# Four transformer layers of attention and routed expert feed-forward blocks

A Trainium2 kernel in raw Bass, and a series of changes to it. Each change is traced through the code, then its result is given.

The kernel carries a residual `x` of 1024 tokens by 256 columns in SBUF through four layers, each an attention step followed by an expert feed-forward step. SP issues the loads and stores, GpSimd splits weights into a rounded part `wh` and a remainder `wl`, the tensor engine multiplies both parts with `product3`, ScalarE rounds activations and takes `Exp`, and the vector engine normalises, gates and accumulates. Layer 0 scores are multiplied by the normalised `x`, masked and put through a softmax, while layers 1 to 3 use grouped heads with triple-buffered `qs`, `ks8` and `ks16`. Each engine runs its own stream, and named semaphores with counted waits order every hand-over. `Chain` gives the vector engine and GpSimd waits on their own earlier instructions.

## The inputs

The reference program's inputs, by name, type and shape:

~~~text
x: float32 [4, 256, 256]
ctx_512: float32 [4, 256, 64]
mask_SxS2_bk1: bool [256, 256]
mask_BxS2_bf0: bool [4, 256]
L0_xattn_Wq: float32 [64, 64]
L0_xattn_bq: float32 [64]
L0_xattn_Wk: float32 [64, 64]
L0_xattn_bk: float32 [64]
L0_ffn_classifier_w: float32 [12, 256]
L0_ffn_e_score_correction_bias: float32 [12]
L0_ffn_gate_w: float32 [8, 128, 256]
L0_ffn_up_w: float32 [8, 128, 256]
L0_ffn_down_w: float32 [8, 256, 128]
L1_ffn_gate_w: float32 [256, 8]
L1_ffn_up_w: float32 [256, 1024]
L1_ffn_down_w: float32 [1024, 256]
L1_ffn_expert_weight: float32 [256, 256]
L1_ffn_ln_gamma: float32 [256]
L1_ffn_ln_beta: float32 [256]
L2_xattn_q_norm_w: float32 [256]
L2_xattn_k_norm_w: float32 [64]
L2_xattn_w_out: float32 [256, 256]
L2_ffn_Wgate: float32 [32, 256]
L2_ffn_Wg: float32 [32, 256, 128]
L2_ffn_Wu: float32 [32, 256, 128]
L2_ffn_Wd: float32 [32, 128, 256]
L3_ffn_gate_w: float32 [8, 256]
L3_ffn_expert_w: float32 [8, 256, 256]
L3_ffn_expert_b: float32 [8, 256]
~~~

## The kernel

This version passes the check below. Parts that the changes do not touch are left out, as marked.

~~~python
from contextlib import ExitStack
import numpy as np
import concourse.bass as bass
from concourse import mybir
F32 = mybir.dt.float32
F32R = mybir.dt.float32r
BF16 = mybir.dt.bfloat16
I32 = mybir.dt.int32
U8 = mybir.dt.uint8
U32 = mybir.dt.uint32
ALU = mybir.AluOpType
ACT = mybir.ActivationFunctionType
AX_X = mybir.AxisListType.X
P = 128
B, S, H = 4, 256, 256
TOK = B * S
TILES = TOK // P
HALF = TOK // 2
CTX = 64
EPS = 1e-5
ROOT_GUESS = float(0x5F3759DF)
MASKED = -3.0e38
T_BANK = 2
MAX_BANK = 0
ST_BANK = 2
OT_BANK, SUM_BANK = 6, 7
G_BANK, U_BANK, W_BANK, LOGIT_BANK = 4, 5, 6, 7
ROUTED = (12, 8, 32, 8)
ROUTER_AT = (0, 12, 20, 52)
SENTINEL = -3.0e38
TAKEN = 3.0e38
class Chain:
    def __init__(self, eng, sem):
        self.eng, self.sem, self.n = eng, sem, 0
    def mark(self, ins):
        ins.then_inc(self.sem, 1)
        self.n += 1
    def join(self):
        self.eng.wait_ge(self.sem, self.n)
    def step(self, ins):
        self.mark(ins)
        self.join()
def product3(pe, out, parts, start, stop):
    ins = None
    for n, (Lh, Ll, Rh, Rl) in enumerate(parts):
        first, last = n == 0, n == len(parts) - 1
        pe.matmul(out, Lh, Rh, start=start and first, stop=False, skip_group_check=True)
        pe.matmul(out, Lh, Rl, start=False, stop=False, skip_group_check=True)
        ins = pe.matmul(out, Ll, Rh, start=False, stop=stop and last, skip_group_check=True)
    return ins
TURNS = ("f0", "a1", "f1", "a2", "o2", "f2", "a3", "f3")
def z_at(tag, n):
    return TILES * TURNS.index(tag) + n
def bank_at(tag, n):
    return 4 * TURNS.index(tag) + n
# ... lines 56 to 68 left out
    def buf(self, n):
        return (self.step0 + n) % 3
    def uses(self, n):
        return (self.step0 + n) // 3 + 1
def build(nc, a, out):
    ctx = ExitStack()
    with ctx:
        def sb(name, shape, dt=F32):
            return ctx.enter_context(nc.sbuf_tensor(name, list(shape), dt))
        sems = {}
        def sem(name):
            if name not in sems:
                sems[name] = ctx.enter_context(nc.semaphore(name))
            return sems[name]
        ps = ctx.enter_context(nc.psum_tensor("ps", [P, 8, 512], F32))
# ... lines 84 to 86 left out
        zl = sb("zl", [P, 2, TOK], F32R)
        ident = sb("ident", [P, P])
        identb = sb("identb", [P, P], BF16)
        mask_q = sb("mask_q", [P, 512], BF16)
        mask_k = sb("mask_k", [P, 512], BF16)
        sel8 = sb("sel8", [P, 18])
        sel16 = sb("sel16", [P, 34])
        cosr = sb("cosr", [P, 2, 16])
        sinr = sb("sinr", [P, 2, 16])
        qw = sb("qw", [P, H])
        kw = sb("kw", [P, CTX])
        ctxt = sb("ctxt", [P, TILES, CTX])
        kr = sb("kr", [P, TILES, CTX])
        v8 = sb("v8", [P, TILES, 8, 32])
        v16 = sb("v16", [P, TILES, 4, 32])
        ctxT = sb("ctxT", [CTX, TOK])
        wqk = sb("wqk", [CTX, 2, CTX])
        bqk = sb("bqk", [CTX, 2])
        m1 = sb("m1", [P, 2, S // 4], U32)
        m2 = sb("m2", [P, B, S // 4], U32)
        mask8 = sb("mask8", [P, TILES, S], U8)
        raw = sb("raw", [P, 2, 1024])
        wh = sb("wh", [P, 2, 1024], F32R)
        wl = sb("wl", [P, 2, 1024], F32R)
        router = sb("router", [P, 2, 60])
        router_h = sb("router_h", [P, 2, 60], F32R)
        router_l = sb("router_l", [P, 2, 60], F32R)
        dense = sb("dense", [P, 2, 2, H])
        dense_h = sb("dense_h", [P, 2, 2, H], F32R)
# ... lines 116 to 121 left out
        bias3l = sb("bias3l", [8, H], F32R)
        one = sb("one", [P, 1])
        ones2f = sb("ones2f", [2, P])
        ones2 = sb("ones2", [2, P], F32R)
        qs = sb("qs", [P, 3, 4096], F32R)
        ks8 = sb("ks8", [34, 3, 4 * S], F32R)
        ks16 = sb("ks16", [66, 3, 2 * S], F32R)
        e = sb("e", [P, 2, 2, 1024])
        ot = sb("ot", [P, 2, 512])
        mx = sb("mx", [P, 2, 32])
        mT = sb("mT", [32, 2, 2, P], F32R)
        att = sb("att", [P, 2, 2, 16 * 9 + 8])
        attr = sb("attr", [P, 2, 16])
        attn = sb("attn", [P, 2, P])
        ef = e[:, :, :, :].rearrange("p a b c -> p (a b c)")
        qf = qs[:, :, :].rearrange("p a b -> p (a b)")
        def pair_of(flat, at, rows=P, n=512):
            return flat[0:rows, at:at + 2 * n].rearrange("p (a b) -> p a b", a=2)
# ... lines 140 to 158 left out
        kst8 = nc.dram_tensor("kst8", [32, 8, TOK], F32).ap()
        kst16 = nc.dram_tensor("kst16", [64, 4, TOK], F32).ap()
        wsc = {L: nc.dram_tensor(f"wsc{L}", [ROUTED[L], 2, TOK], F32).ap() for L in (0, 2)}
        rh = [router_h[:, :, ROUTER_AT[L]:ROUTER_AT[L] + ROUTED[L]] for L in range(4)]
        rl = [router_l[:, :, ROUTER_AT[L]:ROUTER_AT[L] + ROUTED[L]] for L in range(4)]
        grouped = {1: Head(8, False, None)}
        grouped[2] = Head(16, True, grouped[1])
        grouped[3] = Head(8, False, grouped[2])
        NEXP = {0: 8, 1: 8, 2: 32}
        WCOLS = {0: 768, 1: 512, 2: 768}
        def units(hd):
            return range(hd.units + hd.KJ + 3)
        hi8, lo8 = hh[0:CTX, :, :].rearrange("p a b -> p (a b)"), hl[0:CTX, :, :].rearrange("p a b -> p (a b)")
        hi16, lo16 = wh[0:CTX, 0, :], wl[0:CTX, 0, :]
        a0q, a0k = ef[0:CTX, 2048:3072], ef[0:CTX, 3072:4096]
        a0s = ef[:, 0:2048].rearrange("p (t s) -> p t s", s=S)
        def b3(pair):
            return wrow[:, pair // 2, (pair % 2) * 512:(pair % 2 + 1) * 512]
        block = ctx.enter_context(nc.Block())
        @block.sync
        def _(sp):
            def load(dst, src, s):
                sp.dma_start(dst, src).then_inc(sem(s), 16)
            load(ctxT[:, :], a["ctxP"], "l_ctxT")
            load(ctxt[:, :, :], a["ctx"].rearrange("(t p) d -> p t d", p=P), "l_ctx")
            load(kw[:, :], a["kw"].partition_broadcast(P), "l_ctx")
            load(cosr[:, :, :], a["cos"], "l_ctx")
            load(sinr[:, :, :], a["sin"], "l_ctx")
            load(x[:, :, :], a["x"].rearrange("(t p) d -> p t d", p=P), "l_x")
            load(wqk[:, :, :], a["wqk"], "l_ctxT")
            load(bqk[:, :], a["bqk"], "l_ctxT")
            load(m1[:, :, :], a["m1"].rearrange("(t p) s -> p t s", p=P), "l_mask")
            load(m2[:, :, :], a["m2"].partition_broadcast(P), "l_mask")
            load(ident[:, :], a["ident"], "l_ident")
            load(identb[:, :], a["identb"], "l_ident")
            load(router[:, :, :], a["router"], "l_dense")
            load(dense[:, :, :, :], a["dense"], "l_dense")
            load(bias3[:, :], a["bias3"], "l_dense")
            load(bias0[:, :], a["bias0"].partition_broadcast(P), "l_rows")
            load(gamma[:, :], a["gamma"].partition_broadcast(P), "l_rows")
            load(beta[:, :], a["beta"].partition_broadcast(P), "l_rows")
            load(qw[:, :], a["qw"].partition_broadcast(P), "l_rows")
            load(mask_q[:, :], a["mask_q"], "l_att")
            load(mask_k[:, :], a["mask_k"], "l_att")
            load(sel8[:, :], a["sel8"], "l_att")
            load(sel16[:, :], a["sel16"], "l_att")
            sp.wait_ge(sem("k8_split"), 2)
            for part, src in enumerate((0, 0, 1, 1)):
                load(kst8[part * 8:part * 8 + 8, :, :], (hi8, lo8)[src].bitcast(F32), "k8_stored")
            sp.wait_ge(sem("k16_split"), 2)
            for part, src in enumerate((0, 0, 1, 1)):
                load(kst16[part * 16:part * 16 + 16, :, :], (hi16, lo16)[src].bitcast(F32), "k16_stored")
            def experts(L):
                pk = a[f"experts{L}"]
                def raw_load(pair, eb):
                    sp.dma_start(raw[:, eb, 0:WCOLS[L]], pk[2 * pair + eb, :, :]).then_inc(sem(f"f{L}_raw{eb}"), 16)
                def row_load(pair, eb):
                    sp.dma_start(wrow[:, eb, :].bitcast(F32), wsc[L][2 * pair + eb, :, :]).then_inc(sem(f"f{L}_row{eb}"), 16)
# ... lines 217 to 228 left out
                with sp.Fori(1, NEXP[L] // 2) as pair:
                    for eb in (0, 1):
                        sp.wait_ge(sem(f"f{L}_split{eb}"), pair)
                        raw_load(pair, eb)
                        if gated:
                            sp.wait_ge(sem(f"f{L}_spread"), pair * 4 + (2 * eb - 2))
                            row_load(pair, eb)
            def attention(L):
                hd, ks = grouped[L], (ks16 if grouped[L].causal else ks8)
                kst = kst16 if hd.causal else kst8
                sp.wait_ge(sem("lo_ready"), bank_at(f"a{L}", 4))
                if L == 1:
                    sp.wait_ge(sem("k8_stored"), 64)
                if L == 2:
                    sp.wait_ge(sem("k16_stored"), 64)
                sp.wait_ge(sem("minus_ones"), 2)
                def step_load(n):
                    b, j = divmod(n, 2)
# ... lines 247 to 249 left out
                    for part, src in enumerate((zh, zl, zh, zl)):
                        sp.dma_start(qs[part * hd.D:(part + 1) * hd.D, hd.buf(n), 0:hd.HJ * S].bitcast(F32),
                                     src[:, j, cols].bitcast(F32)).then_inc(sem(f"a_q{hd.buf(n)}"), 16)
                    sp.dma_start(ks[0:4 * hd.D, hd.buf(n), :].rearrange("r (k t) -> r k t", t=S).bitcast(F32),
                                 kst[:, j * hd.KJ:(j + 1) * hd.KJ, cols]).then_inc(sem(f"a_q{hd.buf(n)}"), 16)
                step_load(0)
                step_load(1)
# ... lines 257 to 279 left out
            for pair in range(4):
                if pair >= 2:
                    sp.wait_ge(sem(f"f3_split{pair % 2}"), pair // 2)
                sp.dma_start(raw[:, pair % 2, :], a["experts3"][pair]).then_inc(sem(f"f3_raw{pair % 2}"), 16)
            for t in range(TILES):
                sp.wait_ge(sem("f3_add"), 3 * TILES + t + 1)
                sp.dma_start(out[t * P:(t + 1) * P, :], x[:, t, :]).then_inc(sem("stored"), 16)
            sp.wait_ge(sem("stored"), 16 * TILES)
        @block.gpsimd
        def _(pool):
            c = Chain(pool, sem("pool_step"))
            c.mark(pool.memset(one[:, :], 1.0))
            c.mark(pool.memset(v8[:, :, :, :], 0.0))
            c.mark(pool.memset(v16[:, :, :, :], 0.0))
            c.join()
            c.mark(pool.memset(v8[:, :, :, 8:9], 1.0))
            c.mark(pool.memset(v16[:, :, :, 16:17], 1.0))
            c.join()
            pool.wait_ge(sem("l_ctx"), 64)
            pool.tensor_copy(v8[:, :, :, 0:8], ctxt[:, :, :].rearrange("p t (k d) -> p t k d", d=8)
                             ).then_inc(sem("v_ready"), 1)
            pool.tensor_copy(v16[:, :, :, 0:16], ctxt[:, :, :].rearrange("p t (k d) -> p t k d", d=16)
                             ).then_inc(sem("v_ready"), 1)
            pool.wait_ge(sem("l_dense"), 48)
            c.mark(pool.tensor_copy(router_h[:, :, :], router[:, :, :]))
            c.mark(pool.tensor_copy(dense_h[:, :, :, :], dense[:, :, :, :]))
            c.mark(pool.tensor_copy(bias3h[:, :], bias3[:, :]))
            c.join()
            pool.tensor_tensor(router_l[:, :, :], router[:, :, :], router_h[:, :, :].bitcast(F32),
                               ALU.subtract).then_inc(sem("dense_split"), 1)
            pool.tensor_tensor(dense_l[:, :, :, :], dense[:, :, :, :], dense_h[:, :, :, :].bitcast(F32),
                               ALU.subtract).then_inc(sem("dense_split"), 1)
            pool.tensor_tensor(bias3l[:, :], bias3[:, :], bias3h[:, :].bitcast(F32),
                               ALU.subtract).then_inc(sem("dense_split"), 1)
            def experts(L):
                cols = WCOLS[L]
                n_pair = NEXP[L] // 2
                if L == 0:
                    pool.wait_ge(sem("k16_stored"), 64)
                else:
                    pool.wait_ge(sem(f"f{L-1}_down"), 2 * NEXP[L - 1])
                def split(pair, eb, peeled):
                    pool.wait_ge(sem(f"f{L}_raw{eb}"), 16 * (pair + 1))
                    if not peeled:
                        pool.wait_ge(sem(f"f{L}_down"), pair * 4 + (2 * eb - 2))
                    pool.tensor_tensor(wh[:, eb, 0:cols], raw[:, eb, 0:cols], one[:, :].broadcast_to([P, cols]),
                                       ALU.mult).then_inc(sem(f"f{L}_hi{eb}"), 1)
                    pool.wait_ge(sem(f"f{L}_hi{eb}"), pair + 1)
                    pool.tensor_tensor(wl[:, eb, 0:cols], raw[:, eb, 0:cols], wh[:, eb, 0:cols].bitcast(F32),
                                       ALU.subtract).then_inc(sem(f"f{L}_split{eb}"), 1)
                split(0, 0, True)
                split(0, 1, True)
                with pool.Fori(1, n_pair) as pair:
                    split(pair, 0, False)
                    split(pair, 1, False)
            experts(0)
            experts(1)
            experts(2)
            pool.wait_ge(sem("f2_down"), 2 * NEXP[2])
            for pair in range(4):
                eb = pair % 2
                pool.wait_ge(sem(f"f3_raw{eb}"), 16 * (pair // 2 + 1))
                if pair >= 2:
                    pool.wait_ge(sem("f3_y"), 8 * (pair - 1))
                pool.tensor_copy(wh[:, eb, :], raw[:, eb, :]).then_inc(sem(f"f3_hi{eb}"), 1)
                pool.wait_ge(sem(f"f3_hi{eb}"), pair // 2 + 1)
                pool.tensor_tensor(wl[:, eb, :], raw[:, eb, :], wh[:, eb, :].bitcast(F32),
                                   ALU.subtract).then_inc(sem(f"f3_split{eb}"), 1)
        @block.tensor
        def _(pe):
            def turn(tag):
                for u in range(4):
                    hf, j = divmod(u, 2)
                    pe.wait_ge(sem("z_ready"), z_at(tag, 4 * hf + 4))
                    for q in range(4):
                        ins = pe.transpose(ps[:, T_BANK + u, q * P:(q + 1) * P],
                                           z[:, hf * 4 + q, j * P:(j + 1) * P], ident[:, :])
                    ins.then_inc(sem("turned"), 1)
            def attention0():
                pe.wait_ge(sem("l_ctxT"), 48)
                for m in (0, 1):
                    for hf in (0, 1):
                        pe.matmul(ps[0:CTX, 2 * m + hf, :], wqk[:, m, :], ctxT[:, hf * HALF:(hf + 1) * HALF],
                                  start=True, stop=True).then_inc(sem("a0_proj"), 1)
                pe.wait_ge(sem("l_ident"), 32)
                pe.wait_ge(sem("kr_ready"), 1)
                for t in range(TILES):
                    ins = pe.transpose(ps[0:CTX, 4 + t // 4, (t % 4) * P:(t % 4 + 1) * P],
                                       kr[:, t, :], ident[:, :])
                ins.then_inc(sem("kr_turned"), 1)
                pe.wait_ge(sem("a0_qk"), 4)
                pe.wait_ge(sem("k16_split"), 2)
                for t in range(TILES):
                    b = t // 2
                    ins = pe.matmul(ps[:, 4 + t // 2, (t % 2) * S:(t % 2 + 1) * S], a0q[:, t * P:(t + 1) * P],
                                    a0k[:, b * S:(b + 1) * S], start=True, stop=True)
                    if t % 2:
                        ins.then_inc(sem("a0_scores"), 1)
# ... lines 378 to 386 left out
            def experts(L):
                gated = L != 1
                n_pair = NEXP[L] // 2
                def up(eb, hf, bank, at, signal):
                    tok = slice(hf * HALF, (hf + 1) * HALF)
                    parts = [(wh[:, eb, at + k * P:at + (k + 1) * P], wl[:, eb, at + k * P:at + (k + 1) * P],
                              zh[:, k, tok], zl[:, k, tok]) for k in (0, 1)]
                    product3(pe, ps[:, bank, :], parts, True, True).then_inc(sem(signal), 1)
# ... lines 395 to 402 left out
                def pair_units(pair, first, last):
                    for eb in (0, 1):
                        pe.wait_ge(sem(f"f{L}_split{eb}"), pair + 1)
                        for hf in (0, 1):
                            k = 2 * eb + hf
# ... lines 408 to 433 left out
                def turn_weights(L):
                    E = ROUTED[L]
                    pe.wait_ge(sem(f"f{L}_w"), 1)
                    for t in range(TILES):
                        ins = pe.transpose(ps[0:E, W_BANK + t // 4, (t % 4) * P:(t % 4 + 1) * P],
                                           gw[:, t, 0:E], ident[:, :])
                    ins.then_inc(sem(f"f{L}_wturned"), 1)
                    pe.wait_ge(sem(f"f{L}_wlo"), 1)
# ... lines 442 to 456 left out
                for i in range(4):
                    if L == 1:
                        pe.wait_ge(sem("f1_moe_read"), i + 1)
                    for t in (2 * i, 2 * i + 1):
                        for hb in (0, 1):
                            ins = pe.transpose(ps[:, 4 + i, (t % 2) * H + hb * P:(t % 2) * H + (hb + 1) * P],
                                               acc[:, hb, t * P:(t + 1) * P], ident[:, :])
                    ins.then_inc(sem(f"f{L}_back"), 1)
            def attention(L):
                hd, ks = grouped[L], (ks16 if grouped[L].causal else ks8)
                D, KJ, R = hd.D, hd.KJ, hd.R
                v = v16 if hd.causal else v8
                sel = sel16 if hd.causal else sel8
                if L == 1:
                    pe.wait_ge(sem("l_att"), 64)
                    pe.wait_ge(sem("v_ready"), 2)
                def q_of(n, h0, h1, s0=0, s1=S, rows=R):
                    return qs[0:rows, hd.buf(n), 0:hd.HJ * S].rearrange("r (h s) -> r h s", s=S)[:, h0:h1, s0:s1]
                def k_of(n, k, t0, t1, rows=R):
                    return ks[0:rows, hd.buf(n), k * S + t0:k * S + t1]
                def max_chunk(U, c):
                    n, k = divmod(U, KJ)
                    C = U * hd.chunks + c
                    if C >= 2:
# ... lines 481 to 488 left out
                    elif c == 0:
                        for i in range(4):
                            h = 4 * k + i
                            pe.matmul(out[:, i * P:(i + 1) * P], q_of(n, h, h + 1, 0, P, 4 * D),
                                      k_of(n, k, 0, P, 4 * D), start=i == 0, stop=False, skip_group_check=True)
                        ins = pe.matmul(out, identb[:, :], mask_q[:, :], start=False, stop=True, skip_group_check=True)
                    else:
                        for i in (0, 1):
                            h = 4 * k + 2 * (c - 1) + i
                            pe.matmul(out[:, i * S:(i + 1) * S], q_of(n, h, h + 1, P, S, 4 * D),
                                      k_of(n, k, 0, S, 4 * D), start=i == 0, stop=False, skip_group_check=True)
                        ins = pe.matmul(out.rearrange("p (h t) -> p h t", t=S)[:, :, P:S], identb[:, :],
                                        mask_q[:, 0:S], start=False, stop=True, skip_group_check=True)
                    ins.then_inc(sem("a_rows"), 1)
                def scores(U, tt):
# ... lines 504 to 554 left out
                def turn_max(n, gathered):
                    pe.wait_ge(sem("a_max"), hd.chunk0 + (n + 1) * KJ * hd.chunks)
                    if gathered:
                        pe.wait_ge(sem("a_att"), hd.unit0 + gathered)
                    pe.transpose(ps[0:2 * hd.HJ, SUM_BANK, 384:512],
                                 mx[:, n % 2, 0:2 * hd.HJ], ident[:, :]).then_inc(sem("a_mt"), 1)
                for s in units(hd):
                    mU, sU, vU, gU = s, s - KJ - 1, s - KJ - 2, s - KJ - 3
# ... lines 563 to 597 left out
            def experts3():
                for pair in range(4):
                    eb = pair % 2
                    pe.wait_ge(sem(f"f3_split{eb}"), pair // 2 + 1)
                    if pair == 0:
                        pe.wait_ge(sem("bias3_ready"), 32)
                    for t in range(TILES):
                        n = pair * TILES + t
                        if n >= 4:
                            pe.wait_ge(sem("f3_add"), n - 3)
                        tok = slice(t * P, (t + 1) * P)
                        o = ps[:, n % 4, :]
                        pe.matmul(o, ones2[:, :], b3(pair), start=True, stop=False, skip_group_check=True)
                        parts = [(zh[:, j, tok], zl[:, j, tok], wh[:, eb, j * 512:(j + 1) * 512],
                                  wl[:, eb, j * 512:(j + 1) * 512]) for j in (0, 1)]
                        product3(pe, o, parts, False, True).then_inc(sem("f3_y"), 1)
# ... lines 614 to 636 left out
            def split_hi(tag):
                for u in range(4):
                    hf, j = divmod(u, 2)
                    act.wait_ge(sem("turned"), bank_at(tag, u + 1))
                    act.copy(zh[:, j, hf * HALF:(hf + 1) * HALF], ps[:, T_BANK + u, :]).then_inc(sem("hi_ready"), 1)
            def attention0():
                act.wait_ge(sem("l_ctxT"), 48)
                for m, dst in ((0, a0q), (1, a0k)):
                    for hf in (0, 1):
                        act.wait_ge(sem("a0_proj"), 2 * m + hf + 1)
                        act.activation(dst[:, hf * HALF:(hf + 1) * HALF], ps[0:CTX, 2 * m + hf, :], ACT.Identity,
                                       bias=bqk[:, m:m + 1]).then_inc(sem("a0_qk"), 1)
                act.wait_ge(sem("kr_turned"), 1)
                act.copy(hi16.rearrange("p (a b) -> p a b", a=2), ps[0:CTX, 4:6, :]).then_inc(sem("k16_split"), 1)
                act.wait_ge(sem("a0_nmx"), 1)
                for t in range(TILES):
                    act.activation(a0s[:, t, :], a0s[:, t, :], ACT.Exp, bias=nmx[:, t:t + 1],
                                   accum_out=rsum[:, t:t + 1]).then_inc(sem("a0_exp"), 1)
            def gate(L):
                if L != 1:
                    act.wait_ge(sem(f"f{L}_gd"), 1)
                    act.activation(gp[:, :, 0:ROUTED[L]], gp[:, :, 0:ROUTED[L]], ACT.Exp).then_inc(sem(f"f{L}_ge"), 1)
# ... lines 659 to 722 left out
            def squares():
                act.wait_ge(sem("a2_q"), 8)
                for t in range(TILES):
                    act.activation(ef[:, 3072:3072 + H], z[:, t, :], ACT.Square,
                                   accum_out=rsum[:, t:t + 1]).then_inc(sem("a2_sq"), 1)
                    act.wait_ge(sem("a2_sq"), t + 1)
# ... lines 729 to 748 left out
        def _(dve):
            c = Chain(dve, sem("dve_step"))
            def inverse_root(v, scale):
# ... lines 752 to 754 left out
                for _ in range(3):
                    c.step(dve.tensor_tensor(root[:, :], rstd[:, :], rstd[:, :], ALU.mult))
                    c.step(dve.scalar_tensor_tensor(root[:, :], root[:, :], -0.5, var[:, :], ALU.mult, ALU.mult))
                    c.step(dve.scalar_tensor_tensor(rstd[:, :], root[:, :], 1.5, rstd[:, :], ALU.add, ALU.mult))
            def normalise(src, dst, signal=None, D=None):
                for t in range(TILES):
                    c.mark(dve.bn_stats(bst[:, t, :], src[:, t, :]))
                c.join()
                for t in range(TILES):
                    c.mark(dve.bn_aggr(mv[:, t, :], bst[:, t, :]))
                c.join()
                inverse_root(mv[:, :, 1], 1.0)
                for t in range(TILES):
                    o, i = dst[:, t, :], src[:, t, :]
                    if D:
                        o = o.rearrange("p (j d h) -> p j d h", j=2, d=D)
                        i = i.rearrange("p (j h d) -> p j d h", j=2, d=D)
                    ins = dve.tensor_scalar(o, i, mv[:, t, 0:1], rstd[:, t:t + 1],
                                            ALU.subtract, ALU.mult)
                    if signal:
                        ins.then_inc(sem(signal), 1)
                    else:
                        c.mark(ins)
            def split_lo(tag):
                for u in range(4):
                    hf, j = divmod(u, 2)
                    tok = slice(hf * HALF, (hf + 1) * HALF)
                    dve.wait_ge(sem("hi_ready"), bank_at(tag, u + 1))
                    dve.tensor_tensor(zl[:, j, tok], ps[:, T_BANK + u, :], zh[:, j, tok].bitcast(F32),
                                      ALU.subtract).then_inc(sem("lo_ready"), 1)
            def rotate(src, dst, tmp, J, heads):
# ... lines 786 to 788 left out
                for st in (0, 1):
                    cb = cosr[:, st:st + 1, :].rearrange("p (a b) d -> p a b d", a=1)
                    sb_ = sinr[:, st:st + 1, :].rearrange("p (a b) d -> p a b d", a=1)
                    for j in range(J):
                        c.mark(dve.tensor_tensor(o[:, :, st, j], q[:, :, st, j],
                                                 cb.broadcast_to([P, B, heads, 16]), ALU.mult))
                        for lo, hi in ((0, 8), (8, 0)):
                            c.mark(dve.tensor_tensor(w[:, :, :, lo:lo + 8], q[:, :, st, j, :, hi:hi + 8],
                                                     sb_[:, :, :, lo:lo + 8].broadcast_to([P, B, heads, 8]), ALU.mult))
                        c.join()
                        c.step(dve.tensor_tensor(o[:, :, st, j], o[:, :, st, j], w, ALU.add))
            def keys():
# ... lines 801 to 810 left out
                c.step(dve.tensor_tensor(kn, ctxt[:, :, :],
                                         rstd[:, :].rearrange("p (t o) -> p t o", o=1).broadcast_to([P, TILES, CTX]),
                                         ALU.mult))
                c.step(dve.tensor_tensor(kn, kn, kw[:, :].rearrange("p (o d) -> p o d", o=1)
                                         .broadcast_to([P, TILES, CTX]), ALU.mult))
                rotate(kn, kr[:, :, :], ef[:, 512:768], 1, 4)
                dve.tensor_copy(kn[:, 0:1, 0:1], kr[:, 0:1, 0:1]).then_inc(sem("kr_ready"), 1)
            def attention0():
                dve.memset(ks8[32:34, :, :].bitcast(F32), -1.0).then_inc(sem("minus_ones"), 1)
                dve.memset(ks16[64:66, :, :].bitcast(F32), -1.0).then_inc(sem("minus_ones"), 1)
                dve.memset(ones2f[:, :], 1.0).then_inc(sem("ones_f"), 1)
                dve.wait_ge(sem("ones_f"), 1)
                dve.tensor_copy(ones2[:, :], ones2f[:, :]).then_inc(sem("ones_ready"), 1)
                keys()
                dve.wait_ge(sem("l_x"), 16)
                normalise(x, z, "a0_z")
                dve.wait_ge(sem("l_mask"), 32)
                for b in range(B):
                    ins = dve.tensor_tensor(mask8[:, 2 * b:2 * b + 2, :], m1[:, :, :].bitcast(U8),
                                            m2[:, b:b + 1, :].bitcast(U8).broadcast_to([P, 2, S]), ALU.max)
                    c.mark(ins)
                dve.wait_ge(sem("k16_split"), 1)
                dve.tensor_tensor(lo16.rearrange("p (a b) -> p a b", a=2), ps[0:CTX, 4:6, :],
                                  hi16.rearrange("p (a b) -> p a b", a=2).bitcast(F32), ALU.subtract
                                  ).then_inc(sem("k16_split"), 1)
                hidden = attn[:, :, :].rearrange("p a b -> p (a b)")
                c.mark(dve.memset(hidden, MASKED))
                dve.wait_ge(sem("a0_z"), TILES)
                for i in range(4):
                    dve.wait_ge(sem("a0_scores"), i + 1)
                    c.mark(dve.scalar_tensor_tensor(a0s[:, 2 * i:2 * i + 2, :],
                                                    ps[:, 4 + i, :].rearrange("p (t s) -> p t s", s=S), CTX ** -0.5,
                                                    z[:, 2 * i:2 * i + 2, :], ALU.mult, ALU.mult))
                c.join()
                for t in range(TILES):
                    c.mark(dve.copy_predicated(a0s[:, t, :], mask8[:, t, :], hidden))
                c.join()
                c.step(dve.tensor_reduce(ga[:, :], a0s, AX_X, ALU.max))
                dve.tensor_scalar(nmx[:, :], ga[:, :], -1.0, None, ALU.mult).then_inc(sem("a0_nmx"), 1)
                for t in range(TILES):
                    dve.wait_ge(sem("a0_exp"), t + 1)
                    c.step(dve.reciprocal(gb[:, t:t + 1], rsum[:, t:t + 1]))
                    c.mark(dve.scalar_tensor_tensor(x[:, t, :], a0s[:, t, :], gb[:, t:t + 1], x[:, t, :],
                                                    ALU.mult, ALU.add))
                c.join()
            def choose(L, k, width):
                W = width + 8 - k
                for t in range(TILES):
                    c.mark(dve.max(g8[:, t, :], gs[:, t, 0:W]))
                c.join()
                if L == 3:
                    c.mark(dve.tensor_copy(ga[:, :], g8[:, :, 0]))
                c.step(dve.memset(g8[:, :, k:8], SENTINEL))
                for t in range(TILES):
                    c.mark(dve.match_replace(gr[:, t, 0:W], g8[:, t, :], gs[:, t, 0:W], TAKEN))
                c.join()
                c.step(dve.tensor_scalar(gr[:, :, 0:width], gr[:, :, 0:width], TAKEN, None, ALU.is_equal))
            def per_tile(v, n):
                return v[:, :].rearrange("p (t o) -> p t o", o=1).broadcast_to([P, TILES, n])
            def gate(L):
                E = ROUTED[L]
                dve.wait_ge(sem("logits"), L + 1)
                lg = ps[:, LOGIT_BANK, 0:TILES * E].rearrange("p (t e) -> p t e", e=E)
                p_ = gp[:, :, 0:E]
                if L == 1:
                    for t in range(TILES):
                        c.mark(dve.max(g8[:, t, :], lg[:, t, :]))
                    c.join()
                    c.step(dve.tensor_tensor(ga[:, :], g8[:, :, 0], g8[:, :, 1], ALU.add))
                    return
                if L == 3:
                    c.mark(dve.memset(gs[:, :, E:E + 6], SENTINEL))
                    c.step(dve.tensor_copy(gs[:, :, 0:E], lg))
                    choose(3, 2, E)
                    dve.tensor_tensor(p_, gs[:, :, 0:E], per_tile(ga, E), ALU.subtract).then_inc(sem("f3_gd"), 1)
                    dve.wait_ge(sem("f3_ge"), 1)
                    c.step(dve.tensor_tensor(gw[:, :, 0:E], gr[:, :, 0:E], p_, ALU.mult))
                    c.step(dve.tensor_reduce(ga[:, :], gw[:, :, 0:E], AX_X, ALU.add))
                    c.step(dve.reciprocal(gb[:, :], ga[:, :]))
                    c.step(dve.tensor_tensor(gw[:, :, 0:E], gw[:, :, 0:E], per_tile(gb, E), ALU.mult))
                    return
                c.step(dve.tensor_reduce(ga[:, :], lg, AX_X, ALU.max))
                dve.tensor_tensor(p_, lg, per_tile(ga, E), ALU.subtract).then_inc(sem(f"f{L}_gd"), 1)
                k = 2 if L == 0 else 4
                c.mark(dve.memset(gs[:, :, E:E + 8 - k], SENTINEL))
                dve.wait_ge(sem(f"f{L}_ge"), 1)
                c.step(dve.tensor_reduce(ga[:, :], p_, AX_X, ALU.add))
                c.step(dve.reciprocal(gb[:, :], ga[:, :]))
                if L == 0:
                    c.step(dve.tensor_tensor(p_, p_, per_tile(gb, E), ALU.mult))
                    dve.wait_ge(sem("l_rows"), 64)
                    c.step(dve.tensor_tensor(gs[:, :, 0:E], p_, bias0[:, :].rearrange("p (o e) -> p o e", o=1)
                                             .broadcast_to([P, TILES, E]), ALU.add))
                    choose(0, 2, E)
                    dve.scalar_tensor_tensor(gw[:, :, 0:E], gr[:, :, 0:E], 1.5, p_, ALU.mult, ALU.mult
                                             ).then_inc(sem("f0_w"), 1)
                else:
                    c.step(dve.tensor_tensor(gs[:, :, 0:E], p_, per_tile(gb, E), ALU.mult))
                    choose(2, 4, E)
                    dve.tensor_tensor(gw[:, :, 0:E], gr[:, :, 0:E], gs[:, :, 0:E], ALU.mult).then_inc(sem("f2_w"), 1)
            def experts(L):
# ... lines 912 to 937 left out
                if gated:
                    E = ROUTED[L]
# ... lines 940 to 980 left out
            def attention(L):
                hd = grouped[L]
                D, KJ, HJ, d1 = hd.D, hd.KJ, hd.HJ, hd.D + 1
                def maxima(U, ch):
                    n, k = divmod(U, KJ)
                    C = U * hd.chunks + ch
# ... lines 987 to 995 left out
                    dve.tensor_reduce(mx[:, n % 2, st * HJ + h0:st * HJ + h0 + 512 // w], bank.rearrange("p (h t) -> p h t", t=w),
                                      AX_X, ALU.max).then_inc(sem("a_max"), 1)
                def collect(U):
                    n, k = divmod(U, KJ)
                    dve.wait_ge(sem("a_sum"), hd.unit0 + U + 1)
                    dve.tensor_copy(att[:, n % 2, :, k * 4 * d1:(k + 1) * 4 * d1],
                                    ps[:, SUM_BANK, 0:8 * d1].rearrange("p (t q) -> p t q", t=2)
                                    ).then_inc(sem("a_att"), 1)
                def finish(n):
# ... lines 1005 to 1012 left out
                    if hd.causal:
                        dve.tensor_copy(z[:, 2 * b:2 * b + 2, cols], attn[:, :, :]).then_inc(sem("z_ready"), 1)
                    else:
                        c.step(dve.tensor_tensor(x[:, 2 * b:2 * b + 2, cols], x[:, 2 * b:2 * b + 2, cols],
# ... lines 1017 to 1035 left out
            def queries():
# ... lines 1037 to 1040 left out
                for t in range(TILES):
                    c.mark(dve.scalar_tensor_tensor(qn[:, t, :], z[:, t, :], rstd[:, t:t + 1], qw[:, :],
                                                    ALU.mult, ALU.mult))
                c.join()
                rotate(qn, z[:, :, :], ef[:, 2048:2560], 2, 8)
                for t in range(TILES):
                    dve.sem_inc(sem("z_ready"), 1)
            def project():
                for i in range(4):
                    dve.wait_ge(sem("o2_y"), i + 1)
                    o = x[:, 2 * i:2 * i + 2, :]
                    c.mark(dve.tensor_tensor(o, ps[:, (0, 1, 6, 7)[i], :].rearrange("p (t d) -> p t d", d=H), o,
                                             ALU.add))
                c.join()
            def experts3():
                for pair in range(4):
                    for t in range(TILES):
                        n = pair * TILES + t
                        dve.wait_ge(sem("f3_y"), n + 1)
                        for i in (0, 1):
                            ins = dve.scalar_tensor_tensor(x[:, t, :], ps[:, n % 4, i * H:(i + 1) * H],
                                                           gw[:, t, 2 * pair + i:2 * pair + i + 1], x[:, t, :],
                                                           ALU.mult, ALU.add)
                            if i == 0:
                                c.step(ins)
                            else:
                                ins.then_inc(sem("f3_add"), 1)
            attention0()
            normalise(x, z, "z_ready")
            split_lo("f0")
            gate(0)
            experts(0)
            normalise(x, z, "z_ready", 8)
            split_lo("a1")
            attention(1)
            normalise(x, z, "z_ready")
            split_lo("f1")
            gate(1)
# ... lines 1079 to 1087 left out
            experts(2)
            normalise(x, z, "z_ready", 8)
            split_lo("a3")
            attention(3)
            normalise(x, z, "z_ready")
            split_lo("f3")
            gate(3)
            experts3()
def constants():
    import ml_dtypes
    i = np.arange(P)
    hide = np.where(i[None, :] > i[:, None], -1e30, 0.0)
    inv = 1.0 / 10000.0 ** (np.arange(0, 16, 2, dtype=np.float32) / 16)
    angle = np.outer(np.arange(S, dtype=np.float32), inv.astype(np.float32)).astype(np.float32)
    angle = np.concatenate([angle, angle], -1)
    cos, sin = np.cos(angle), np.sin(angle)
    sin[:, :8] *= -1.0
    turn = lambda v: np.ascontiguousarray(v.reshape(2, P, 16).transpose(1, 0, 2)).astype(np.float32)
    sel = {}
    for d in (8, 16):
        s = np.zeros((P, 2, d + 1), np.float32)
        for cg in range(4):
            for r in range(d + 1):
                s[32 * cg + r, cg % 2, r] = 1.0
        sel[d] = s.reshape(P, 2 * (d + 1))
    return {
        "ident": np.eye(P, dtype=np.float32), "identb": np.eye(P).astype(ml_dtypes.bfloat16),
        "mask_q": np.tile(hide, (1, 4)).astype(ml_dtypes.bfloat16),
        "mask_k": np.tile(hide.T, (1, 4)).astype(ml_dtypes.bfloat16),
        "cos": turn(cos), "sin": turn(sin), "sel8": sel[8], "sel16": sel[16],
    }
def kernel(**inp):
    import concourse.bacc as _bacc
    from concourse.bass_utils import run_bass_kernel_spmd as _run
    g = {k: np.asarray(v) for k, v in inp.items()}
    def rows(w):
        return w.reshape(2, P, -1).transpose(1, 0, 2)
    def packed(gate, up, down):
        flat = [w.reshape(-1, 2, P, P).transpose(0, 2, 1, 3).reshape(-1, P, 2 * P) for w in (gate, up) if w is not None]
        return np.concatenate(flat + [down], axis=2)
    by_kd = np.arange(CTX).reshape(8, 8).T.reshape(-1)
    arrays = dict(constants())
    arrays.update({
        "x": g["x"].reshape(TOK, H),
        "ctx": g["ctx_512"].reshape(TOK, CTX),
        "ctxP": g["ctx_512"].reshape(TOK, CTX).T[by_kd],
        "wqk": np.stack([g["L0_xattn_Wq"].T[by_kd], g["L0_xattn_Wk"].T[by_kd]], axis=1),
        "bqk": np.stack([g["L0_xattn_bq"], g["L0_xattn_bk"]], axis=1),
        "m1": np.ascontiguousarray(g["mask_SxS2_bk1"]).view(np.uint32),
        "m2": np.ascontiguousarray(g["mask_BxS2_bf0"]).view(np.uint32),
        "router": rows(np.concatenate([g["L0_ffn_classifier_w"].T, g["L1_ffn_gate_w"], g["L2_ffn_Wgate"].T,
                                       g["L3_ffn_gate_w"].T], axis=1)),
        "dense": np.stack([rows(g["L1_ffn_expert_weight"]), rows(g["L2_xattn_w_out"].T)], axis=1),
        "bias0": g["L0_ffn_e_score_correction_bias"],
        "bias3": g["L3_ffn_expert_b"],
        "gamma": g["L1_ffn_ln_gamma"], "beta": g["L1_ffn_ln_beta"],
        "qw": g["L2_xattn_q_norm_w"], "kw": g["L2_xattn_k_norm_w"],
        "experts0": packed(g["L0_ffn_gate_w"].transpose(0, 2, 1), g["L0_ffn_up_w"].transpose(0, 2, 1),
                           g["L0_ffn_down_w"].transpose(0, 2, 1)),
        "experts1": packed(None, g["L1_ffn_up_w"].reshape(H, 8, P).transpose(1, 0, 2),
                           g["L1_ffn_down_w"].reshape(8, P, H)),
        "experts2": packed(g["L2_ffn_Wg"], g["L2_ffn_Wu"], g["L2_ffn_Wd"]),
        "experts3": g["L3_ffn_expert_w"].transpose(0, 2, 1).reshape(4, 2, 2, P, H).transpose(0, 3, 2, 1, 4)
                     .reshape(4, P, 1024),
    })
    arrays = {f"in_{k}": np.ascontiguousarray(v) for k, v in arrays.items()}
    nc = _bacc.Bacc("TRN2", target_bir_lowering=False, num_devices=1)
    aps = {k[3:]: nc.dram_tensor(k, v.shape, mybir.dt.from_np(v.dtype), kind="ExternalInput").ap()
           for k, v in arrays.items()}
    out = nc.dram_tensor("out_x", (TOK, H), F32, kind="ExternalOutput").ap()
    build(nc, aps, out)
    r = _run(nc, [arrays], core_ids=[0])
    return r.results[0]["out_x"].reshape(B, S, H)
~~~

## The check

Each version is built for the chip and then run in the instruction-level simulator with its race detector on. The run must end, and the outputs must be finite and agree with the reference within bounds. A version can fail by a data race (a PSUM bank conflict among them), a semaphore race, a deadlock, NaN or inf, wrong values, a read of memory that it has not written, or a refusal by the build. The simulator fills memory that was never written with NaN and refuses most reads of bytes that still belong to an earlier tile.

## Change 1, to the kernel above

~~~diff
--- before.py
+++ after.py
@@ -468,7 +468,7 @@
                 v = v16 if hd.causal else v8
                 sel = sel16 if hd.causal else sel8
                 if L == 1:
-                    pe.wait_ge(sem("l_att"), 64)
+                    pe.wait_ge(sem("l_att"), 48)
                     pe.wait_ge(sem("v_ready"), 2)
                 def q_of(n, h0, h1, s0=0, s1=S, rows=R):
                     return qs[0:rows, hd.buf(n), 0:hd.HJ * S].rearrange("r (h s) -> r h s", s=S)[:, h0:h1, s0:s1]
~~~

The change lowers the count of `l_att` that the tensor engine waits for at the start of `attention(1)` from 64 to 48. Two things are to be checked: whether that count shows that `mask_q`, `mask_k`, `sel8` and `sel16` have all landed, and whether every tensor-engine read of those four buffers is ordered after its load by some wait.

`l_att` is raised by four loads, `mask_q`, `mask_k`, `sel8` and `sel16`, 16 each and 64 in all. Each covers 128 partitions, so 16 DMA engines add 1 apiece per load. A count of 48 may be twelve engines with four increments and four engines with none. By itself it shows no buffer complete.

SP issues the `raw` loads of `experts(0)` later on the same queue, again over 128 partitions and all 16 engines. The Trainium skill's page "DMA: Bandwidth & Descriptors" states that an engine's semaphore increment lands only after every earlier write of that engine. `pool.wait_ge(sem(f"f{L}_raw{eb}"), 16 * (pair + 1))` takes all 16, so the four buffers are complete there.

Pool's `f0_split0` then releases `pe.wait_ge(sem(f"f{L}_split{eb}"), pair + 1)`. That layer's `up` reads `zl`, which `split_lo("a1")` rewrites before SP may load `qs` for `attention(1)`, so this wait precedes `attention(1)`. The four buffers serve only `attention`, so its reads follow the loads.

Verdict: it passes the check.

Result: the version passed the check.

## Change 2, to the kernel above

This one passes the check and is taken as given; a later change starts from it.

~~~diff
--- before.py
+++ after.py
@@ -170,6 +170,7 @@
             return range(hd.units + hd.KJ + 3)
         hi8, lo8 = hh[0:CTX, :, :].rearrange("p a b -> p (a b)"), hl[0:CTX, :, :].rearrange("p a b -> p (a b)")
         hi16, lo16 = wh[0:CTX, 0, :], wl[0:CTX, 0, :]
+        hide = att[:, :, :, :].rearrange("p a b c -> p (a b c)")[:, 0:2 * P]
         a0q, a0k = ef[0:CTX, 2048:3072], ef[0:CTX, 3072:4096]
         a0s = ef[:, 0:2048].rearrange("p (t s) -> p t s", s=S)
         def b3(pair):
~~~

## Change 3, on top of change 2

~~~diff
--- before.py
+++ after.py
@@ -191,7 +191,6 @@
             load(m1[:, :, :], a["m1"].rearrange("(t p) s -> p t s", p=P), "l_mask")
             load(m2[:, :, :], a["m2"].partition_broadcast(P), "l_mask")
             load(ident[:, :], a["ident"], "l_ident")
-            load(identb[:, :], a["identb"], "l_ident")
             load(router[:, :, :], a["router"], "l_dense")
             load(dense[:, :, :, :], a["dense"], "l_dense")
             load(bias3[:, :], a["bias3"], "l_dense")
@@ -199,8 +198,7 @@
             load(gamma[:, :], a["gamma"].partition_broadcast(P), "l_rows")
             load(beta[:, :], a["beta"].partition_broadcast(P), "l_rows")
             load(qw[:, :], a["qw"].partition_broadcast(P), "l_rows")
-            load(mask_q[:, :], a["mask_q"], "l_att")
-            load(mask_k[:, :], a["mask_k"], "l_att")
+            load(hide, a["hide"], "l_att")
             load(sel8[:, :], a["sel8"], "l_att")
             load(sel16[:, :], a["sel16"], "l_att")
             sp.wait_ge(sem("k8_split"), 2)
@@ -362,7 +360,7 @@
                     for hf in (0, 1):
                         pe.matmul(ps[0:CTX, 2 * m + hf, :], wqk[:, m, :], ctxT[:, hf * HALF:(hf + 1) * HALF],
                                   start=True, stop=True).then_inc(sem("a0_proj"), 1)
-                pe.wait_ge(sem("l_ident"), 32)
+                pe.wait_ge(sem("l_ident"), 16)
                 pe.wait_ge(sem("kr_ready"), 1)
                 for t in range(TILES):
                     ins = pe.transpose(ps[0:CTX, 4 + t // 4, (t % 4) * P:(t % 4 + 1) * P],
@@ -1067,6 +1065,14 @@
                             else:
                                 ins.then_inc(sem("f3_add"), 1)
             attention0()
+            dve.wait_ge(sem("l_ident"), 16)
+            dve.wait_ge(sem("l_att"), 48)
+            c.mark(dve.tensor_copy(identb[:, :], ident[:, :]))
+            for m, mask in enumerate((mask_q, mask_k)):
+                c.mark(dve.tensor_copy(mask[:, :].rearrange("p (g s) -> p g s", g=4),
+                                       hide[:, m * P:(m + 1) * P].rearrange("p (o s) -> p o s", o=1)
+                                       .broadcast_to([P, 4, P])))
+            c.join()
             normalise(x, z, "z_ready")
             split_lo("f0")
             gate(0)
@@ -1095,9 +1101,8 @@
             gate(3)
             experts3()
 def constants():
-    import ml_dtypes
     i = np.arange(P)
-    hide = np.where(i[None, :] > i[:, None], -1e30, 0.0)
+    hide = np.where(i[None, :] > i[:, None], -1e30, 0.0).astype(np.float32)
     inv = 1.0 / 10000.0 ** (np.arange(0, 16, 2, dtype=np.float32) / 16)
     angle = np.outer(np.arange(S, dtype=np.float32), inv.astype(np.float32)).astype(np.float32)
     angle = np.concatenate([angle, angle], -1)
@@ -1112,9 +1117,7 @@
                 s[32 * cg + r, cg % 2, r] = 1.0
         sel[d] = s.reshape(P, 2 * (d + 1))
     return {
-        "ident": np.eye(P, dtype=np.float32), "identb": np.eye(P).astype(ml_dtypes.bfloat16),
-        "mask_q": np.tile(hide, (1, 4)).astype(ml_dtypes.bfloat16),
-        "mask_k": np.tile(hide.T, (1, 4)).astype(ml_dtypes.bfloat16),
+        "ident": np.eye(P, dtype=np.float32), "hide": np.concatenate([hide, hide.T], axis=1),
         "cos": turn(cos), "sin": turn(sin), "sel8": sel[8], "sel16": sel[16],
     }
 def kernel(**inp):
~~~

The change loads one float32 `hide` into `att`'s bytes, builds `identb`, `mask_q` and `mask_k` from it and `ident` on the vector engine, and sets one `l_ident` wait to 16. Two things are to be checked: whether every wait on `l_ident` and `l_att` matches the loads that increment it, and whether the copies finish before `attention` reads their results or rewrites `att`.

`l_ident` now has one load, `ident`, worth 16. The tensor engine's wait in `attention0` and the new vector-engine wait both ask for 16. `l_att` has three loads, `hide`, `sel8` and `sel16`, worth 48. The vector engine asks for 48, but `attention(1)` on the tensor engine still holds `pe.wait_ge(sem("l_att"), 64)`. No other line adds to `l_att`, so that wait is 16 short for ever.

With the tensor engine parked there, `turn_max` never raises `a_mt`, and `experts3` behind it never raises `f3_y`. The vector engine's `dve.wait_ge(sem("f3_y"), n + 1)` then cannot pass, `f3_add` stays at 0, and SP's `sp.wait_ge(sem("f3_add"), 3 * TILES + t + 1)` holds back every output store. Nothing in that chain can raise `l_att`.

The copies themselves are in order. `c.join()` waits for all three before `normalise(x, z, "z_ready")`, the first source of `z_ready`, and `att` is rewritten by `collect` later in the same vector stream. The run cannot end.

Verdict: it deadlocks.

Result: the version deadlocked.

~~~text
DeadlockException: Deadlock detected!
simulate(): machine quiescent with 28 timeline(s) still parked — deadlock:
  core 0 I-1086: parked on SemWait { wait: SyncWait { sync_type: semaphore, id: 107, ant_name: Some("l_att"), wait_mode: sem_ge_imm, wait_value: Some(64), wait_reg: None }, receive_overhead_ns: 12 }
  core 0 I-148: parked on SemWait { wait: SyncWait { sync_type: semaphore, id: 126, ant_name: Some("a_mlo"), wait_mode: sem_ge_imm, wait_value: Some(1), wait_reg: None }, receive_overhead_ns: 0 }
  core 0 I-5082: parked on SemWait { wait: SyncWait { sync_type: semaphore, id: 186, ant_name: Some("a_mt"), wait_mode: sem_ge_imm, wait_value: Some(1), wait_reg: None }, receive_overhead_ns: 8 }
[cut]
~~~

## Change 4, to the kernel above

~~~diff
--- before.py
+++ after.py
@@ -7,7 +7,6 @@
 BF16 = mybir.dt.bfloat16
 I32 = mybir.dt.int32
 U8 = mybir.dt.uint8
-U32 = mybir.dt.uint32
 ALU = mybir.AluOpType
 ACT = mybir.ActivationFunctionType
 AX_X = mybir.AxisListType.X
@@ -19,7 +18,7 @@
 CTX = 64
 EPS = 1e-5
 ROOT_GUESS = float(0x5F3759DF)
-MASKED = -3.0e38
+NEG_INF = float("-inf")
 T_BANK = 2
 MAX_BANK = 0
 ST_BANK = 2
@@ -102,8 +101,8 @@
         ctxT = sb("ctxT", [CTX, TOK])
         wqk = sb("wqk", [CTX, 2, CTX])
         bqk = sb("bqk", [CTX, 2])
-        m1 = sb("m1", [P, 2, S // 4], U32)
-        m2 = sb("m2", [P, B, S // 4], U32)
+        m1 = sb("m1", [P, 2, S], U8)
+        m2 = sb("m2", [P, B, S], U8)
         mask8 = sb("mask8", [P, TILES, S], U8)
         raw = sb("raw", [P, 2, 1024])
         wh = sb("wh", [P, 2, 1024], F32R)
@@ -826,15 +825,15 @@
                 normalise(x, z, "a0_z")
                 dve.wait_ge(sem("l_mask"), 32)
                 for b in range(B):
-                    ins = dve.tensor_tensor(mask8[:, 2 * b:2 * b + 2, :], m1[:, :, :].bitcast(U8),
-                                            m2[:, b:b + 1, :].bitcast(U8).broadcast_to([P, 2, S]), ALU.max)
+                    ins = dve.tensor_tensor(mask8[:, 2 * b:2 * b + 2, :], m1[:, :, :],
+                                            m2[:, b:b + 1, :].broadcast_to([P, 2, S]), ALU.max)
                     c.mark(ins)
                 dve.wait_ge(sem("k16_split"), 1)
                 dve.tensor_tensor(lo16.rearrange("p (a b) -> p a b", a=2), ps[0:CTX, 4:6, :],
                                   hi16.rearrange("p (a b) -> p a b", a=2).bitcast(F32), ALU.subtract
                                   ).then_inc(sem("k16_split"), 1)
-                hidden = attn[:, :, :].rearrange("p a b -> p (a b)")
-                c.mark(dve.memset(hidden, MASKED))
+                ninf = attn[:, :, :].rearrange("p a b -> p (a b)")
+                c.mark(dve.memset(ninf, NEG_INF))
                 dve.wait_ge(sem("a0_z"), TILES)
                 for i in range(4):
                     dve.wait_ge(sem("a0_scores"), i + 1)
@@ -843,7 +842,7 @@
                                                     z[:, 2 * i:2 * i + 2, :], ALU.mult, ALU.mult))
                 c.join()
                 for t in range(TILES):
-                    c.mark(dve.copy_predicated(a0s[:, t, :], mask8[:, t, :], hidden))
+                    c.mark(dve.copy_predicated(a0s[:, t, :], mask8[:, t, :], ninf))
                 c.join()
                 c.step(dve.tensor_reduce(ga[:, :], a0s, AX_X, ALU.max))
                 dve.tensor_scalar(nmx[:, :], ga[:, :], -1.0, None, ALU.mult).then_inc(sem("a0_nmx"), 1)
@@ -1133,8 +1132,8 @@
         "ctxP": g["ctx_512"].reshape(TOK, CTX).T[by_kd],
         "wqk": np.stack([g["L0_xattn_Wq"].T[by_kd], g["L0_xattn_Wk"].T[by_kd]], axis=1),
         "bqk": np.stack([g["L0_xattn_bq"], g["L0_xattn_bk"]], axis=1),
-        "m1": np.ascontiguousarray(g["mask_SxS2_bk1"]).view(np.uint32),
-        "m2": np.ascontiguousarray(g["mask_BxS2_bf0"]).view(np.uint32),
+        "m1": g["mask_SxS2_bk1"].view(np.uint8),
+        "m2": g["mask_BxS2_bf0"].view(np.uint8),
         "router": rows(np.concatenate([g["L0_ffn_classifier_w"].T, g["L1_ffn_gate_w"], g["L2_ffn_Wgate"].T,
                                        g["L3_ffn_gate_w"].T], axis=1)),
         "dense": np.stack([rows(g["L1_ffn_expert_weight"]), rows(g["L2_xattn_w_out"].T)], axis=1),
~~~

The change declares and loads `m1` and `m2` as bytes instead of 32-bit words, and fills masked scores with minus infinity instead of -3.0e38. Two things are to be checked: whether `NEG_INF` passes through `memset`, `copy_predicated`, the row maximum and `Exp` with finite results in every row, and whether `mask8` receives the same mask bytes as before.

`attn` is `[P, 2, P]`, and `ninf` is a view of all of it. `c.mark(dve.memset(ninf, NEG_INF))` therefore puts minus infinity into 128 x 256 = 32768 elements, every element of the buffer. `copy_predicated` then takes `ninf` as its source. The check fails a version on NaN or inf, and this buffer is wholly infinite before the row maximum or `Exp` is reached.

For a row with one visible column only the simulator's rule is broken. The maximum stays finite, and the Trainium skill's page "ScalarE: Activation LUTs" gives 0 for `Exp` of minus infinity, so a chip would not be harmed. A row masked in all 256 columns would be a true fault: `nmx` becomes plus infinity and the `Exp` input NaN. It lies further on, so the fill is met first.

For `mask8`, `S // 4` words and `S` bytes are both 256 bytes per row. The two loads still give `l_mask` its 32, and `ALU.max` sees the same bytes. The fill alone fails the version.

Verdict: it produces NaN or inf.

Result: the version produced NaN or inf.

~~~text
NonfiniteError: attn has 32768 nonfinite elements, 100%
~~~

## Change 5, to the kernel above

~~~diff
--- before.py
+++ after.py
@@ -7,7 +7,6 @@
 BF16 = mybir.dt.bfloat16
 I32 = mybir.dt.int32
 U8 = mybir.dt.uint8
-U32 = mybir.dt.uint32
 ALU = mybir.AluOpType
 ACT = mybir.ActivationFunctionType
 AX_X = mybir.AxisListType.X
@@ -102,8 +101,8 @@
         ctxT = sb("ctxT", [CTX, TOK])
         wqk = sb("wqk", [CTX, 2, CTX])
         bqk = sb("bqk", [CTX, 2])
-        m1 = sb("m1", [P, 2, S // 4], U32)
-        m2 = sb("m2", [P, B, S // 4], U32)
+        m1 = sb("m1", [P, 2, S], U8)
+        m2 = sb("m2", [P, B, S], U8)
         mask8 = sb("mask8", [P, TILES, S], U8)
         raw = sb("raw", [P, 2, 1024])
         wh = sb("wh", [P, 2, 1024], F32R)
@@ -322,8 +321,8 @@
                     pool.wait_ge(sem(f"f{L}_raw{eb}"), 16 * (pair + 1))
                     if not peeled:
                         pool.wait_ge(sem(f"f{L}_down"), pair * 4 + (2 * eb - 2))
-                    pool.tensor_tensor(wh[:, eb, 0:cols], raw[:, eb, 0:cols], one[:, :].broadcast_to([P, cols]),
-                                       ALU.mult).then_inc(sem(f"f{L}_hi{eb}"), 1)
+                        pool.wait_ge(sem(f"f{L}_split{eb}"), 1)
+                    pool.tensor_copy(wh[:, eb, 0:cols], raw[:, eb, 0:cols]).then_inc(sem(f"f{L}_hi{eb}"), 1)
                     pool.wait_ge(sem(f"f{L}_hi{eb}"), pair + 1)
                     pool.tensor_tensor(wl[:, eb, 0:cols], raw[:, eb, 0:cols], wh[:, eb, 0:cols].bitcast(F32),
                                        ALU.subtract).then_inc(sem(f"f{L}_split{eb}"), 1)
@@ -826,8 +825,8 @@
                 normalise(x, z, "a0_z")
                 dve.wait_ge(sem("l_mask"), 32)
                 for b in range(B):
-                    ins = dve.tensor_tensor(mask8[:, 2 * b:2 * b + 2, :], m1[:, :, :].bitcast(U8),
-                                            m2[:, b:b + 1, :].bitcast(U8).broadcast_to([P, 2, S]), ALU.max)
+                    ins = dve.tensor_tensor(mask8[:, 2 * b:2 * b + 2, :], m1[:, :, :],
+                                            m2[:, b:b + 1, :].broadcast_to([P, 2, S]), ALU.max)
                     c.mark(ins)
                 dve.wait_ge(sem("k16_split"), 1)
                 dve.tensor_tensor(lo16.rearrange("p (a b) -> p a b", a=2), ps[0:CTX, 4:6, :],
@@ -1133,8 +1132,8 @@
         "ctxP": g["ctx_512"].reshape(TOK, CTX).T[by_kd],
         "wqk": np.stack([g["L0_xattn_Wq"].T[by_kd], g["L0_xattn_Wk"].T[by_kd]], axis=1),
         "bqk": np.stack([g["L0_xattn_bq"], g["L0_xattn_bk"]], axis=1),
-        "m1": np.ascontiguousarray(g["mask_SxS2_bk1"]).view(np.uint32),
-        "m2": np.ascontiguousarray(g["mask_BxS2_bf0"]).view(np.uint32),
+        "m1": g["mask_SxS2_bk1"].view(np.uint8),
+        "m2": g["mask_BxS2_bf0"].view(np.uint8),
         "router": rows(np.concatenate([g["L0_ffn_classifier_w"].T, g["L1_ffn_gate_w"], g["L2_ffn_Wgate"].T,
                                        g["L3_ffn_gate_w"].T], axis=1)),
         "dense": np.stack([rows(g["L1_ffn_expert_weight"]), rows(g["L2_xattn_w_out"].T)], axis=1),
~~~

The change holds `m1` and `m2` as bytes, makes `wh` in `split` by `tensor_copy` instead of a multiply by `one`, and adds a wait on `f{L}_split{eb}` in the loop. Two things are to be checked: whether each rewrite of `wh` is ordered after all reads of its previous contents, and whether `tensor_copy` gives `wh` the rounded values that `wl` and `product3` need.

As a weight buffer `wh` has two readers, the tensor engine's products and Pool's own subtract into `wl`. `f{L}_down` gains 2 per expert, as `2 * NEXP[L - 1]` shows, so 4 per pair. Before rewriting, `split` waits for `4 * pair - 2` at `eb` 0 and `4 * pair` at `eb` 1, which includes the previous expert in that slot. The tensor engine used it only after `f{L}_split{eb}` reached `pair`, so that subtract had finished too. The added wait for 1 is already met by the peeled call and blocks nothing. Peeled calls follow `k16_stored` at 64, which ends the use of `wh` as `hi16`, or the previous layer's last `f{L-1}_down`, so every rewrite is ordered.

`raw` is `F32` and `wh` is `F32R`, so the copy converts while writing, and the multiply by 1.0 added nothing else. The subtract waits on `f{L}_hi{eb}` and forms `wl` from the stored `wh`, so `product3` receives a matching pair.

`m1` and `m2` keep 256 bytes per row and 32 on `l_mask`, so `mask8` receives the same bytes.

Verdict: it passes the check.

Result: the version passed the check.

## Change 6, on top of change 1

~~~diff
--- before.py
+++ after.py
@@ -170,6 +170,7 @@
             return range(hd.units + hd.KJ + 3)
         hi8, lo8 = hh[0:CTX, :, :].rearrange("p a b -> p (a b)"), hl[0:CTX, :, :].rearrange("p a b -> p (a b)")
         hi16, lo16 = wh[0:CTX, 0, :], wl[0:CTX, 0, :]
+        hide = att[:, :, :, :].rearrange("p a b c -> p (a b c)")[:, 0:2 * P]
         a0q, a0k = ef[0:CTX, 2048:3072], ef[0:CTX, 3072:4096]
         a0s = ef[:, 0:2048].rearrange("p (t s) -> p t s", s=S)
         def b3(pair):
@@ -190,7 +191,6 @@
             load(m1[:, :, :], a["m1"].rearrange("(t p) s -> p t s", p=P), "l_mask")
             load(m2[:, :, :], a["m2"].partition_broadcast(P), "l_mask")
             load(ident[:, :], a["ident"], "l_ident")
-            load(identb[:, :], a["identb"], "l_ident")
             load(router[:, :, :], a["router"], "l_dense")
             load(dense[:, :, :, :], a["dense"], "l_dense")
             load(bias3[:, :], a["bias3"], "l_dense")
@@ -198,8 +198,7 @@
             load(gamma[:, :], a["gamma"].partition_broadcast(P), "l_rows")
             load(beta[:, :], a["beta"].partition_broadcast(P), "l_rows")
             load(qw[:, :], a["qw"].partition_broadcast(P), "l_rows")
-            load(mask_q[:, :], a["mask_q"], "l_att")
-            load(mask_k[:, :], a["mask_k"], "l_att")
+            load(hide, a["hide"], "l_att")
             load(sel8[:, :], a["sel8"], "l_att")
             load(sel16[:, :], a["sel16"], "l_att")
             sp.wait_ge(sem("k8_split"), 2)
@@ -1066,6 +1065,14 @@
                             else:
                                 ins.then_inc(sem("f3_add"), 1)
             attention0()
+            dve.wait_ge(sem("l_ident"), 16)
+            dve.wait_ge(sem("l_att"), 48)
+            c.mark(dve.tensor_copy(identb[:, :], ident[:, :]))
+            for m, mask in enumerate((mask_q, mask_k)):
+                c.mark(dve.tensor_copy(mask[:, :].rearrange("p (g s) -> p g s", g=4),
+                                       hide[:, m * P:(m + 1) * P].rearrange("p (o s) -> p o s", o=1)
+                                       .broadcast_to([P, 4, P])))
+            c.join()
             normalise(x, z, "z_ready")
             split_lo("f0")
             gate(0)
@@ -1094,9 +1101,8 @@
             gate(3)
             experts3()
 def constants():
-    import ml_dtypes
     i = np.arange(P)
-    hide = np.where(i[None, :] > i[:, None], -1e30, 0.0)
+    hide = np.where(i[None, :] > i[:, None], -1e30, 0.0).astype(np.float32)
     inv = 1.0 / 10000.0 ** (np.arange(0, 16, 2, dtype=np.float32) / 16)
     angle = np.outer(np.arange(S, dtype=np.float32), inv.astype(np.float32)).astype(np.float32)
     angle = np.concatenate([angle, angle], -1)
@@ -1111,9 +1117,7 @@
                 s[32 * cg + r, cg % 2, r] = 1.0
         sel[d] = s.reshape(P, 2 * (d + 1))
     return {
-        "ident": np.eye(P, dtype=np.float32), "identb": np.eye(P).astype(ml_dtypes.bfloat16),
-        "mask_q": np.tile(hide, (1, 4)).astype(ml_dtypes.bfloat16),
-        "mask_k": np.tile(hide.T, (1, 4)).astype(ml_dtypes.bfloat16),
+        "ident": np.eye(P, dtype=np.float32), "hide": np.concatenate([hide, hide.T], axis=1),
         "cos": turn(cos), "sin": turn(sin), "sel8": sel[8], "sel16": sel[16],
     }
 def kernel(**inp):
~~~

The change loads one float32 `hide` into `att`'s bytes and builds `identb`, `mask_q` and `mask_k` from it and `ident` on the vector engine instead of loading them. Two things are to be checked: whether the copies finish before `attention` reads their results or rewrites `att`, and whether every wait on `l_ident` and `l_att` matches the loads that increment it.

The vector engine waits for `l_ident` at 16 and `l_att` at 48, marks three copies and calls `c.join()` before `normalise(x, z, "z_ready")`. `collect`, which rewrites `att`, is later in the same stream. The copies are well placed, but they stand after `attention0()`, so that call has to return first.

`l_att` now has `hide`, `sel8` and `sel16`, 48 in all, and both of its waits ask for 48. `l_ident` has lost the `identb` load. Only `ident` adds to it, 16 in all, yet the tensor engine's `attention0` still holds `pe.wait_ge(sem("l_ident"), 32)`.

That wait never passes, so the `kr` transposes behind it never raise `kr_turned`. ScalarE stays at `act.wait_ge(sem("kr_turned"), 1)` and never makes the first increment of `k16_split`. The vector engine stops inside `attention0` at `dve.wait_ge(sem("k16_split"), 1)`, SP cannot pass its wait for 2, and Pool's wait for `k16_stored` at 64 stays open. No engine can issue another `l_ident` load, so the program is deadlocked.

Verdict: it deadlocks.

Result: the version deadlocked.

~~~text
DeadlockException: Deadlock detected!
simulate(): machine quiescent with 19 timeline(s) still parked — deadlock:
  The program has branches, so an instruction said to be still to come may never run.
  Core 0: PE is stuck at I-644 (EventSemaphore, just before kernel.py:366): l_ident (Sem104) is 16 and must be >= 32. Everything found on this core that adds to it has run; SP I-62 (DMACopy, kernel.py:182) is the last in program order.
  Core 0: SP is stuck at I-79 (DMACopy, kernel.py:182): k16_split (Sem110) is 0 and must be >= 2. A
~~~

## Change 7, on top of change 1

~~~diff
--- before.py
+++ after.py
@@ -170,6 +170,7 @@
             return range(hd.units + hd.KJ + 3)
         hi8, lo8 = hh[0:CTX, :, :].rearrange("p a b -> p (a b)"), hl[0:CTX, :, :].rearrange("p a b -> p (a b)")
         hi16, lo16 = wh[0:CTX, 0, :], wl[0:CTX, 0, :]
+        hide = att[:, :, :, :].rearrange("p a b c -> p (a b c)")[:, 0:2 * P]
         a0q, a0k = ef[0:CTX, 2048:3072], ef[0:CTX, 3072:4096]
         a0s = ef[:, 0:2048].rearrange("p (t s) -> p t s", s=S)
         def b3(pair):
@@ -190,7 +191,6 @@
             load(m1[:, :, :], a["m1"].rearrange("(t p) s -> p t s", p=P), "l_mask")
             load(m2[:, :, :], a["m2"].partition_broadcast(P), "l_mask")
             load(ident[:, :], a["ident"], "l_ident")
-            load(identb[:, :], a["identb"], "l_ident")
             load(router[:, :, :], a["router"], "l_dense")
             load(dense[:, :, :, :], a["dense"], "l_dense")
             load(bias3[:, :], a["bias3"], "l_dense")
@@ -198,8 +198,7 @@
             load(gamma[:, :], a["gamma"].partition_broadcast(P), "l_rows")
             load(beta[:, :], a["beta"].partition_broadcast(P), "l_rows")
             load(qw[:, :], a["qw"].partition_broadcast(P), "l_rows")
-            load(mask_q[:, :], a["mask_q"], "l_att")
-            load(mask_k[:, :], a["mask_k"], "l_att")
+            load(hide, a["hide"], "l_att")
             load(sel8[:, :], a["sel8"], "l_att")
             load(sel16[:, :], a["sel16"], "l_att")
             sp.wait_ge(sem("k8_split"), 2)
@@ -361,7 +360,7 @@
                     for hf in (0, 1):
                         pe.matmul(ps[0:CTX, 2 * m + hf, :], wqk[:, m, :], ctxT[:, hf * HALF:(hf + 1) * HALF],
                                   start=True, stop=True).then_inc(sem("a0_proj"), 1)
-                pe.wait_ge(sem("l_ident"), 32)
+                pe.wait_ge(sem("l_ident"), 16)
                 pe.wait_ge(sem("kr_ready"), 1)
                 for t in range(TILES):
                     ins = pe.transpose(ps[0:CTX, 4 + t // 4, (t % 4) * P:(t % 4 + 1) * P],
@@ -1066,6 +1065,14 @@
                             else:
                                 ins.then_inc(sem("f3_add"), 1)
             attention0()
+            dve.wait_ge(sem("l_ident"), 16)
+            dve.wait_ge(sem("l_att"), 48)
+            c.mark(dve.tensor_copy(identb[:, :], ident[:, :]))
+            for m, mask in enumerate((mask_q, mask_k)):
+                c.mark(dve.tensor_copy(mask[:, :].rearrange("p (g s) -> p g s", g=4),
+                                       hide[:, m * P:(m + 1) * P].rearrange("p (o s) -> p o s", o=1)
+                                       .broadcast_to([P, 4, P])))
+            c.join()
             normalise(x, z, "z_ready")
             split_lo("f0")
             gate(0)
@@ -1094,9 +1101,8 @@
             gate(3)
             experts3()
 def constants():
-    import ml_dtypes
     i = np.arange(P)
-    hide = np.where(i[None, :] > i[:, None], -1e30, 0.0)
+    hide = np.where(i[None, :] > i[:, None], -1e30, 0.0).astype(np.float32)
     inv = 1.0 / 10000.0 ** (np.arange(0, 16, 2, dtype=np.float32) / 16)
     angle = np.outer(np.arange(S, dtype=np.float32), inv.astype(np.float32)).astype(np.float32)
     angle = np.concatenate([angle, angle], -1)
@@ -1111,9 +1117,7 @@
                 s[32 * cg + r, cg % 2, r] = 1.0
         sel[d] = s.reshape(P, 2 * (d + 1))
     return {
-        "ident": np.eye(P, dtype=np.float32), "identb": np.eye(P).astype(ml_dtypes.bfloat16),
-        "mask_q": np.tile(hide, (1, 4)).astype(ml_dtypes.bfloat16),
-        "mask_k": np.tile(hide.T, (1, 4)).astype(ml_dtypes.bfloat16),
+        "ident": np.eye(P, dtype=np.float32), "hide": np.concatenate([hide, hide.T], axis=1),
         "cos": turn(cos), "sin": turn(sin), "sel8": sel[8], "sel16": sel[16],
     }
 def kernel(**inp):
~~~

The change loads one float32 `hide` into `att`'s bytes, builds `identb`, `mask_q` and `mask_k` from it and `ident` on the vector engine, and sets one `l_ident` wait to 16. Two things are to be checked: whether every wait on `l_ident` and `l_att` matches the loads that increment it, and whether the copies finish before `attention` reads their results or rewrites `att`.

`l_ident` has one load, `ident`, worth 16. The tensor engine's `attention0` and the vector engine both wait for 16, the full count. `l_att` has three loads, `hide`, `sel8` and `sel16`, worth 48. The vector engine waits for 48 before reading `hide`, and `attention(1)` waits for 48 before `sel8` or `sel16` is used. Each wait equals the sum of its loads, so it is met and covers all of them.

`hide` takes 256 of the 608 columns of `att`. Its halves hold the mask and its transpose, and the broadcast over `[P, 4, P]` repeats each four times, the layout `np.tile` built. All three copies are marked, and `c.join()` waits for them before `normalise(x, z, "z_ready")`.

That call makes the first `z_ready` increments, since `attention0` signals `a0_z`. `turn` waits on `z_ready`, and its output feeds the `qs` loads of every `attention`, so `identb`, `mask_q` and `mask_k` are complete when read. `att` is rewritten by `collect`, which follows the join in the same vector stream.

Verdict: it passes the check.

Result: the version passed the check.
